# A change to a kernel

A Trainium2 kernel in Tile for eight cores. Each change is traced through the code before it is run; then its result is given, and at the end why.

## The inputs

From the reference program:

~~~python
kernel_name = 'mk_conv_preact_d1_conv_nchw64_6bfd1a'
_drawn_inputs = setup_float32
def setup_float32(seed: int = 0):
    np.random.seed(seed)
    _w = jnp.asarray
    def _rec_inputs():
        import jax
        import jax.numpy as jnp
        _gk = jax.random.key(0)
        x = -0.000125 + 0.9999 * jax.random.normal(jax.random.fold_in(_gk, 1), (32, 64, 128, 128), jnp.float32)
        return x
    x = _rec_inputs()
    def _L0_conv_setup():
        import jax, jax.numpy as jnp
        import numpy as np
        B, CIN, COUT = (32, 64, 64)
        H = W = 128
        N_HEADS = 4
        MODES_X, MODES_Y = (64, 512)
        MPX = MODES_X // N_HEADS
        MPY = MODES_Y // N_HEADS
        WY = MPY // 2 + 1
        key = jax.random.key(0)
        k1, k2, k3 = jax.random.split(key, 3)
        x = jax.random.normal(k1, (B, CIN, H, W), dtype=jnp.float32)
        weights_real = jax.random.normal(k2, (N_HEADS, CIN, COUT, MPX, WY), dtype=jnp.float32) * 0.01
        weights_imag = jax.random.normal(k3, (N_HEADS, CIN, COUT, MPX, WY), dtype=jnp.float32) * 0.01
        bias = jnp.zeros((COUT, 1, 1), dtype=jnp.float32)
        return {'x': x, 'weights_real': weights_real, 'weights_imag': weights_imag, 'bias': bias}
    _L0_conv_all = _L0_conv_setup()
    _L0_conv_in = {k: v for k, v in _L0_conv_all.items() if k in ('weights_real', 'weights_imag', 'bias', )}
    del _L0_conv_all
    return {
        "x": x,
        "L0_conv_weights_real": _L0_conv_in["weights_real"],
        "L0_conv_weights_imag": _L0_conv_in["weights_imag"],
        "L0_conv_bias": _L0_conv_in["bias"],
    }
def setup_float32(seed=0):
    import zlib
    import numpy as np
    out = dict(_drawn_inputs(seed))
    spreads = {'L0_conv_bias': (0.0, 0.1)}
    factors = {}
    for name, (base, spread) in spreads.items():
        noise = np.random.default_rng([zlib.crc32(name.encode()), seed]).standard_normal(out[name].shape)
        drawn = base * np.exp(spread * noise) if base else spread * noise
        out[name] = jnp.asarray(drawn.astype(out[name].dtype))
    for name, factor in factors.items():
        out[name] = (out[name] * factor).astype(out[name].dtype)
    return out
def setup_inputs():
    return {k: jnp.asarray(v).astype(jnp.bfloat16) for k, v in setup_float32(0).items()}
~~~

## The kernel

This version passes the check below.

~~~python
import numpy as np
import ml_dtypes
from concourse import mybir
from concourse.libnrt import PhysicalAddress, get_dma_mask_from_physical, logical_to_physical_core_id
DT = mybir.dt.bfloat16
F32 = mybir.dt.float32
ALU = mybir.AluOpType
ACTF = mybir.ActivationFunctionType
GROUPS = [list(range(8))]
NB = 4
OD, OC, OS, ON, OP, OT, OG, OH, NCST = 0, 256, 321, 386, 452, 580, 836, 964, 1092
def input_shard_spec():
    return {
        "x": (("core_a", "core_b", "hbm"), None, None, None),
        "L0_conv_weights_real": (("core_a", "core_b"), None, None, "hbm", None),
        "L0_conv_weights_imag": (("core_a", "core_b"), None, None, "hbm", None),
    }
def _constants():
    s = 1.0 / np.sqrt(128.0)
    n = np.arange(128)
    c = np.zeros((128, NCST), np.float64)
    kx = np.arange(64)
    for q in range(2):
        h = 2 * (n % 64) + q
        phi = 2 * np.pi * ((h[:, None] * kx[None, :]) % 128) / 128
        blk = np.stack([np.cos(phi), -np.sin(phi)], axis=-1)
        c[:, OD + 128 * q : OD + 128 * (q + 1)] = s * blk.reshape(128, 128)
    ky = np.arange(65)
    th = 2 * np.pi * ((n[:, None] * ky[None, :]) % 128) / 128
    C, S = np.cos(th), np.sin(th)
    C[:, 64], S[:, 64] = 0.0, (-1.0) ** n
    c[:, OC : OC + 65] = s * C
    c[:, OS : OS + 65] = s * S
    c[:, ON : ON + 65] = -s * C
    for i in range(64):
        c[64 + i, OP + i] = -1.0
        c[i, OP + 64 + i] = 1.0
    for r in range(128):
        c[r, OT + r] = 1.0
        if r % 2 == 1:
            c[r, OT + 128 + r - 1] = -1.0
        else:
            c[r, OT + 128 + r + 1] = 1.0
    k = np.arange(64)
    a = np.where(k == 0, 1.0, 2.0)
    c[0:64, OG : OG + 128] = s * a[:, None] * np.cos(2 * np.pi * ((k[:, None] * n[None, :]) % 128) / 128)
    k = np.arange(1, 64)
    c[64:127, OG : OG + 128] = s * 2.0 * np.sin(2 * np.pi * ((k[:, None] * n[None, :]) % 128) / 128)
    c[127, OG : OG + 128] = s * (-1.0) ** n
    for kk in range(128):
        kxh, R, g, cc = kk // 64, (kk // 8) % 8, (kk // 2) % 4, kk % 2
        kxx = 8 * R + 4 * kxh + g
        for q in range(2):
            h = 2 * np.arange(64) + q
            phi = 2 * np.pi * ((h * kxx) % 128) / 128
            c[kk, OH + 64 * q : OH + 64 * (q + 1)] = s * (np.cos(phi) if cc == 0 else -np.sin(phi))
    f = np.zeros((128, 193), np.float32)
    f[:, 0:128] = 1.0
    sel = ((n % 64) // 2)[:, None] == np.arange(32)[None, :]
    f[:, 128:160] = sel
    f[:, 160:192] = sel
    f[:, 192] = np.where(n < 64, 128.0, 0.0)
    return c.astype(ml_dtypes.bfloat16), f
def kernel(tc, ins, outs):
    nc = tc.nc
    Pool = mybir.EngineType.Pool
    x, wr, wi, bias = ins["x"], ins["L0_conv_weights_real"], ins["L0_conv_weights_imag"], ins["L0_conv_bias"]
    out = outs[0]
    cst_np, f_np = _constants()
    cst_d = nc.inline_tensor(cst_np, name="cst_d")
    f_d = nc.inline_tensor(f_np, name="f_d")
    pid = nc.sync.partition_id()
    def mm(o, l, r, start=True, stop=True):
        nc.tensor.matmul(o, l, r, start=start, stop=stop, skip_group_check=True)
    with (
        tc.sbuf_pool(name="one", bufs=1) as one,
        tc.sbuf_pool(name="two", bufs=2) as two,
        tc.sbuf_pool(name="xp", bufs=8) as xp,
        tc.psum_pool(name="ps", bufs=4) as pp,
    ):
        cst = one.tile([128, NCST], DT, name="cst")
        fst = one.tile([128, 193], F32, name="fst")
        bia = one.tile([1, 64], DT, name="bia")
        bia128 = one.tile([1, 64], DT, name="bia128")
        W = one.tile([128, 64, 8, 65], DT, name="W")
        Yr = one.tile([128, 2, 2, 65, 32], DT, name="Yr")
        lnd = one.tile([128, 3, 7168], DT, name="lnd")
        land = [lnd[:, i, :].rearrange("p (r c f) -> p r c f", r=7, c=4) for i in range(3)]
        early = lnd[:].rearrange("p a b -> p (a b)")[:, 7168:]
        nc.scalar.dma_start(out=cst[:], in_=cst_d[:, :])
        nc.scalar.dma_start(out=fst[:], in_=f_d[:, :])
        nc.scalar.dma_start(out=bia[:], in_=bias[:, :, :].rearrange("c a b -> (a b) c"))
        nc.vector.tensor_scalar_mul(bia128[:], bia[:], 128.0)
        xt = {}
        def load_x(b, t):
            xx = xp.tile([128, 8, 2, 128], DT, name="xx")
            nc.sync.dma_start(
                out=xx[:].rearrange("k i q w -> k i (q w)"),
                in_=x[b, 16 * t : 16 * t + 16].flatten().rearrange("(i k f) -> k i f", k=128, f=256),
            )
            xt[b, t] = xx
        def load_w(oh):
            for c, w in enumerate((wr, wi)):
                nc.sync.dma_start(
                    out=W[64 * c : 64 * c + 64, 32 * oh : 32 * oh + 32].rearrange("i o m f -> i (o m f)"),
                    in_=w[0, :, 32 * oh : 32 * oh + 32].rearrange("i o m f -> i (o m f)"),
                )
        def stage1(b, t, j, A, bst):
            xx = xt[b, t]
            for g in (j // 2, j // 2 + 1):
                nc.vector.bn_stats(bst[:, 4 * t + g, :], xx[:, 2 * g : 2 * g + 2].rearrange("k i q w -> k (q w) i"))
            ps = pp.tile([128, 2, 512], F32, name="ps")
            for i in range(4):
                for q in range(2):
                    for p in range(2):
                        mm(
                            ps[:, p, 128 * i : 128 * i + 128],
                            xx[64 * p : 64 * p + 64, j + i, q, :],
                            cst[64 * p : 64 * p + 64, OD + 128 * q : OD + 128 * q + 128],
                            start=q == 0,
                            stop=q == 1,
                        )
            ch = 8 * t + j
            dst = A.rearrange("w m (c p) -> w p c m", p=2)[:, :, ch : ch + 4, :]
            src = ps[:].rearrange("w p (i m) -> w p i m", i=4)
            if j == 0 and b == 0:
                nc.vector.tensor_copy(dst, src)
            else:
                nc.scalar.copy(dst, src)
        def stats(bst):
            T = two.tile([128, 2, 32], F32, name="T")
            v = bst[:].rearrange("p g (e s) -> p g e s", e=2)
            sq = T[:, 1, :].rearrange("p (g e) -> p g e", e=2)
            nc.vector.tensor_copy(T[:, 0, :].rearrange("p (g e) -> p g e", e=2), v[:, :, :, 1])
            nc.vector.tensor_tensor(sq, v[:, :, :, 1], v[:, :, :, 1], ALU.mult)
            nc.vector.scalar_tensor_tensor(sq, sq, 256.0, v[:, :, :, 2], ALU.mult, ALU.add)
            ps = pp.tile([128, 2, 512], F32, name="ps")
            mm(ps[:, 0, 0:64], fst[:, 0:128], T[:].rearrange("p s g -> p (s g)"))
            pr = two.tile([128, 2, 32], F32, name="pr")
            nc.vector.tensor_tensor(
                pr[:], ps[:, 0, 0:64].rearrange("p (s g) -> p s g", s=2),
                fst[:, 128:192].rearrange("p (s g) -> p s g", s=2), ALU.mult,
            )
            st = two.tile([128, 6], F32, name="st6")
            nc.vector.tensor_reduce(st[:, 0:2], pr[:], mybir.AxisListType.X, ALU.add)
            nc.vector.tensor_scalar_mul(st[:, 0:1], st[:, 0:1], 1.0 / 128.0)
            nc.vector.tensor_tensor(st[:, 2:3], st[:, 0:1], st[:, 0:1], ALU.mult)
            nc.vector.scalar_tensor_tensor(st[:, 3:4], st[:, 1:2], 1.0 / 32768.0, st[:, 2:3], ALU.mult, ALU.subtract)
            nc.vector.tensor_scalar(st[:, 3:4], st[:, 3:4], 0.0, 1e-5, ALU.max, ALU.add)
            nc.scalar.activation(st[:, 3:4], st[:, 3:4], ACTF.Sqrt)
            nc.vector.reciprocal(st[:, 4:5], st[:, 3:4])
            nc.vector.tensor_tensor(st[:, 5:6], st[:, 0:1], fst[:, 192:193], ALU.mult)
            return st
        def stage2(A, st, Xs, s):
            if True:
                ps = pp.tile([128, 2, 512], F32, name="ps")
                for k in range(8):
                    o = ps[:, k // 4, 65 * (k % 4) : 65 * (k % 4) + 65]
                    re, im = A[:, 2 * (8 * s + k), :], A[:, 2 * (8 * s + k) + 1, :]
                    mm(o[0:64], re, cst[:, OC : OC + 65], stop=False)
                    mm(o[64:128], re, cst[:, OS : OS + 65], stop=False)
                    mm(o[0:64], im, cst[:, OS : OS + 65], start=False)
                    mm(o[64:128], im, cst[:, ON : ON + 65], start=False)
                src = ps[:, :, 0:260]
                dst = Xs[:, s, :].rearrange("p (a f) -> p a f", a=2)
                if s % 2 == 0:
                    nc.scalar.mul(dst, src, st[:, 4:5])
                else:
                    nc.vector.tensor_scalar_mul(dst, src, st[:, 4:5])
                if s == 0:
                    nc.vector.tensor_scalar(
                        Xs[:, 0, 0:1], ps[:, 0, 0:1], st[:, 5:6], st[:, 4:5], ALU.subtract, ALU.mult
                    )
        def a2a1(Xs, Xm):
            with tc.collective(replica_groups=GROUPS, shared_outs=[Xm[:, 0]], sems=1, stream="a") as cc:
                inc = cc.remote_dma_broadcast_einops(
                    Xm[:, 0], Xs, remote_sem=cc.sems[0], rearrange="R p S f -> S p R f"
                )
                cc.wait_inc(cc.sems[0], inc, acquire=[Xm[:, 0]])
        def perm(Xm, i):
            src = Xm[:, 0].rearrange("p r f -> p (r f)")
            dst = Xm[:, 1].rearrange("p r f -> p (r f)")
            if True:
                ps = pp.tile([128, 2, 512], F32, name="ps")
                for j in range(2):
                    lo = 832 * i + 416 * j
                    mm(ps[:, j, 0:416], cst[:, OP : OP + 128], src[:, lo : lo + 416])
                d = dst[:, 832 * i : 832 * i + 832].rearrange("p (a f) -> p a f", a=2)
                if i % 2 == 0:
                    nc.scalar.copy(d, ps[:, :, 0:416])
                else:
                    nc.vector.tensor_copy(d, ps[:, :, 0:416])
        def mix(Xm, kxh, Ym, o0, on, k0):
            xv = Xm[:].rearrange("p c r (e f) -> p (c r e) f", e=2)
            kstep = 1024 // on
            if True:
                kn = min(kstep, 65 - k0)
                ps = pp.tile([128, 2, 512], F32, name="ps")
                psv = ps[:].rearrange("p a (k o) -> p (a k) o", o=on)
                for k in range(kn):
                    for g in range(4):
                        kx = 4 * kxh + g
                        mm(psv[32 * g : 32 * g + 32, k, :], xv[:, :, 65 * g + k0 + k], W[:, o0 : o0 + on, kx, k0 + k])
                a, b = o0 // 32, (o0 + on) // 32
                dst = Ym[:, a:b, k0 : k0 + kn, :]
                src = psv[:, 0:kn, :].rearrange("p k (a o) -> p a k o", o=32)
                if (k0 // kstep) % 2 == 0:
                    nc.vector.tensor_copy(dst, src)
                else:
                    nc.scalar.copy(dst, src)
        def a2a2(Ym, c, kxh, a, b):
            dst = Yr[64 * kxh : 64 * kxh + 64, c % 2, a:b].rearrange("p a k o -> p (a k o)")
            with tc.collective(replica_groups=GROUPS, shared_outs=[dst], sems=1, stream="a") as cc:
                inc = cc.remote_dma_broadcast_einops(
                    dst, Ym[kxh::2, a:b].rearrange("p a k o -> p (a k o)"), remote_sem=cc.sems[0],
                    rearrange="R (g c S) f -> S (R g c) f", sizes={"g": 4, "c": 2},
                )
                cc.wait_inc(cc.sems[0], inc, acquire=[dst])
        def inv_t(c, j):
            ps = pp.tile([128, 2, 512], F32, name="ps")
            for p in range(2):
                for i in range(4):
                    o = 2 * (4 * j + i) + p
                    for sg in range(2):
                        mm(
                            ps[64 * sg : 64 * sg + 64, p, 128 * i : 128 * i + 128],
                            Yr[:, c % 2, o // 32, sg : sg + 64, o % 32],
                            cst[:, OT + 128 * sg : OT + 128 * sg + 128],
                        )
            Yt = two.tile([128, 2, 4, 128], DT, name="Yt")
            nc.scalar.copy(Yt[:].rearrange("k p i m -> k p (i m)"), ps[:])
            bv = bia128[:].rearrange("a (f p) -> a p f", p=2)[:, :, 4 * j : 4 * j + 4]
            nc.vector.tensor_tensor(Yt[0:1, :, :, 0], Yt[0:1, :, :, 0], bv, ALU.add)
            return Yt
        def inv_w(Yt):
            ps = pp.tile([128, 2, 512], F32, name="ps")
            for p in range(2):
                for i in range(4):
                    mm(ps[:, p, 128 * i : 128 * i + 128], Yt[:, p, i, :], cst[:, OG : OG + 128])
            V = two.tile([128, 2, 512], DT, name="V")
            nc.scalar.copy(V[:], ps[:])
            return V
        def inv_h(c, j, V):
            ps = pp.tile([128, 2, 512], F32, name="ps")
            for q in range(2):
                for p in range(2):
                    mm(ps[64 * p : 64 * p + 64, q, :], cst[:, OH + 64 * q : OH + 64 * q + 64], V[:, p, :])
            ot = two.tile([128, 4, 2, 128], DT, name="ot")
            xx = xt[c, j // 2]
            jj = 4 * (j % 2)
            nc.vector.tensor_tensor(
                ot[:], ps[:].rearrange("h q (i w) -> h i q w", i=4), xx[:, jj : jj + 4], ALU.add
            )
            return ot
        def send(c, j, ot, n):
            ld = land[n % 3]
            with tc.collective(
                replica_groups=GROUPS, shared_outs=[ld], sems=1, stream=f"o{n % 2}", alternate_barrier_sems=True
            ) as cc:
                (sem,) = cc.sems
                for arm in tc.SwitchCoreId([Pool], n=128):
                    r = arm.logical % 8
                    tgt = logical_to_physical_core_id(arm.logical - r, arm.node_id_4)
                    if r == 0:
                        inc = 0
                        for q in range(1, 8):
                            src = logical_to_physical_core_id(arm.logical + q, arm.node_id_4)
                            inc += get_dma_mask_from_physical(src, tgt).bit_count()
                        cc.wait_entry_barrier(synchronizes=[])
                        cc.wait_inc(sem, inc, acquire=[ld])
                    else:
                        pa = PhysicalAddress.from_phys(tgt, node_id=arm.node_id_4)
                        cc.remote_dma(
                            ld[:, r - 1], ot[:].rearrange("h c q w -> h c (q w)"), remote_sem=sem,
                            pid=pa.pnc, routing_id=pa.rid,
                            dma_engine_mask=get_dma_mask_from_physical(arm.pa.phys, tgt),
                        )
            with tc.If(pid == 0):
                for r in range(8):
                    nc.sync.dma_start(
                        out=out[NB * r + c, 8 * j : 8 * j + 8].flatten().rearrange("(i k f) -> k i f", k=128, f=256),
                        in_=ot[:].rearrange("k i q w -> k i (q w)") if r == 0 else ld[:, r - 1],
                    )
        tiles = [(b, t) for b in range(NB) for t in range(4)]
        for bt in tiles[:4]:
            load_x(*bt)
        load_w(0)
        for bt in tiles[4:8]:
            load_x(*bt)
        nx = 8
        S = {}
        def s1(c, t, j):
            if t == 0 and j == 0:
                if c == 1:
                    S["A", c] = early[:, 0:8192].rearrange("p (m f) -> p m f", f=64)
                else:
                    S["A", c] = one.tile([128, 128, 64], DT, name="P", tag="P")[:]
                S["bst", c] = two.tile([128, 16, 6], F32, name="bst")
            stage1(c, t, j, S["A", c], S["bst", c])
        def s2(c, s):
            if s == 0:
                S["st", c] = stats(S["bst", c])
                if c == 1:
                    S["Xs", c] = early[:, 8192:12352].rearrange("p (s f) -> p s f", s=8)
                else:
                    S["Xs", c] = two.tile([128, 8, 520], DT, name="Q", tag="Q")[:]
            stage2(S["A", c], S["st", c], S["Xs", c], s)
        def ex1(c):
            S["Xm", c] = one.tile([128, 2, 8, 520], DT, name="Xm", tag="P")
            a2a1(S["Xs", c], S["Xm", c])
        def mx(c, kxh, k0):
            if k0 == 0:
                S["Ym", c, kxh] = two.tile([128, 2, 65, 32], DT, name="Ym", tag="Q")
            mix(S["Xm", c], kxh, S["Ym", c, kxh], 0, 64, k0)
            if k0 == 64:
                a2a2(S["Ym", c, kxh], c, kxh, 0, 2)
        def mx0(oh, kxh, k0):
            mix(S["Xm", 0], kxh, Ym0[kxh], 32 * oh, 32, k0)
            if k0 == 64:
                a2a2(Ym0[kxh], 0, kxh, oh, oh + 1)
        def steps(f, *args):
            return [lambda a=a: f(*a) for a in args]
        def front1(c):
            return steps(s1, *[(c, t, j) for t in range(4) for j in (0, 4)])
        def front2(c):
            return steps(s2, *[(c, s) for s in range(8)])
        def front3(c):
            p = [lambda i=i: perm(S["Xm", c], i) for i in range(5)]
            return p, steps(mx, *[(c, h, k) for h in range(2) for k in range(0, 65, 16)])
        def run(fs):
            for f in fs:
                f()
        run(front1(0))
        run(front2(0))
        ex1(0)
        nc.vector.tensor_copy(W[0:1, 32, 0, 0:1], S["Xm", 0][0:1, 0, 7, 519:520])
        nc.vector.tensor_copy(W[64:65, 32, 0, 0:1], S["Xm", 0][64:65, 0, 7, 519:520])
        load_w(1)
        for i in range(5):
            perm(S["Xm", 0], i)
        Ym0 = [two.tile([128, 2, 65, 32], DT, name="Ym", tag="Q") for _ in range(2)]
        run(steps(mx0, *[(0, h, k) for h in range(2) for k in (0, 32, 64)]))
        run(front1(1))
        run(front2(1))
        plan = {}
        for c in range(NB):
            for j in range(8):
                plan[c, j] = []
        plan[0, 0] = steps(mx0, *[(1, 0, k) for k in (0, 32, 64)])
        plan[0, 1] = steps(mx0, *[(1, 1, k) for k in (0, 32, 64)]) + [lambda: ex1(1)]
        for c in range(1, NB):
            if c > 1:
                f = front1(c)
                plan[c - 2, 6] += f[0:2]
                plan[c - 2, 7] += f[2:5]
                g = front2(c)
                plan[c - 1, 0] += f[5:8] + g[0:1]
                plan[c - 1, 1] += g[1:5]
                plan[c - 1, 2] += g[5:8] + [lambda c=c: ex1(c)]
            p, m = front3(c)
            plan[c - 1, 4] += p + m[0:2]
            plan[c - 1, 5] += m[2:9]
            plan[c - 1, 6] = m[9:10] + plan[c - 1, 6]
        V = inv_w(inv_t(0, 0))
        n = 0
        for c in range(NB):
            for j in range(8):
                todo = plan[c, j]
                k = len(todo)
                ot = inv_h(c, j, V)
                send(c, j, ot, n)
                n += 1
                if j % 2 == 1 and nx < 16:
                    load_x(*tiles[nx])
                    nx += 1
                run(todo[: k // 4])
                if n < 8 * NB:
                    Yt = inv_t(n // 8, n % 8)
                run(todo[k // 4 : k // 2])
                if n < 8 * NB:
                    V = inv_w(Yt)
                run(todo[k // 2 :])
~~~

## The check

Each version is built for the chip and then run in the instruction-level simulator with its race detector on. The run must end, and the outputs must be finite and agree with the reference within bounds. A version can fail by a data race, a semaphore race, a deadlock, NaN or inf, wrong values, a read of memory that it has not written, or a refusal by the build. The simulator fills memory that was never written with NaN and refuses most reads of bytes that still belong to an earlier tile. Tile gives a tile its slot at its first write; tiles of one tag take their slots in the order in which the code first writes them, while other ready work may be reordered; a deadlock over slots is found when the kernel is built.

## Change 1, to the kernel above

~~~diff
--- before.py
+++ after.py
@@ -75,7 +75,7 @@
     with (
         tc.sbuf_pool(name="one", bufs=1) as one,
         tc.sbuf_pool(name="two", bufs=2) as two,
-        tc.sbuf_pool(name="xp", bufs=8) as xp,
+        tc.sbuf_pool(name="xp", bufs=9) as xp,
         tc.psum_pool(name="ps", bufs=4) as pp,
     ):
         cst = one.tile([128, NCST], DT, name="cst")
@@ -83,14 +83,11 @@
         bia = one.tile([1, 64], DT, name="bia")
         bia128 = one.tile([1, 64], DT, name="bia128")
         W = one.tile([128, 64, 8, 65], DT, name="W")
-        Yr = one.tile([128, 2, 2, 65, 32], DT, name="Yr")
+        Yr = one.tile([128, 3, 65, 32], DT, name="Yr")
         lnd = one.tile([128, 3, 7168], DT, name="lnd")
         land = [lnd[:, i, :].rearrange("p (r c f) -> p r c f", r=7, c=4) for i in range(3)]
-        early = lnd[:].rearrange("p a b -> p (a b)")[:, 7168:]
         nc.scalar.dma_start(out=cst[:], in_=cst_d[:, :])
         nc.scalar.dma_start(out=fst[:], in_=f_d[:, :])
-        nc.scalar.dma_start(out=bia[:], in_=bias[:, :, :].rearrange("c a b -> (a b) c"))
-        nc.vector.tensor_scalar_mul(bia128[:], bia[:], 128.0)
         xt = {}
         def load_x(b, t):
             xx = xp.tile([128, 8, 2, 128], DT, name="xx")
@@ -99,11 +96,11 @@
                 in_=x[b, 16 * t : 16 * t + 16].flatten().rearrange("(i k f) -> k i f", k=128, f=256),
             )
             xt[b, t] = xx
-        def load_w(oh):
+        def load_w(a, b):
             for c, w in enumerate((wr, wi)):
                 nc.sync.dma_start(
-                    out=W[64 * c : 64 * c + 64, 32 * oh : 32 * oh + 32].rearrange("i o m f -> i (o m f)"),
-                    in_=w[0, :, 32 * oh : 32 * oh + 32].rearrange("i o m f -> i (o m f)"),
+                    out=W[64 * c : 64 * c + 64, 16 * a : 16 * b].rearrange("i o m f -> i (o m f)"),
+                    in_=w[0, :, 16 * a : 16 * b].rearrange("i o m f -> i (o m f)"),
                 )
         def stage1(b, t, j, A, bst):
             xx = xt[b, t]
@@ -123,7 +120,7 @@
             ch = 8 * t + j
             dst = A.rearrange("w m (c p) -> w p c m", p=2)[:, :, ch : ch + 4, :]
             src = ps[:].rearrange("w p (i m) -> w p i m", i=4)
-            if j == 0 and b == 0:
+            if b == 0 and (t, j) == (3, 4):
                 nc.vector.tensor_copy(dst, src)
             else:
                 nc.scalar.copy(dst, src)
@@ -208,14 +205,19 @@
                     nc.vector.tensor_copy(dst, src)
                 else:
                     nc.scalar.copy(dst, src)
-        def a2a2(Ym, c, kxh, a, b):
-            dst = Yr[64 * kxh : 64 * kxh + 64, c % 2, a:b].rearrange("p a k o -> p (a k o)")
-            with tc.collective(replica_groups=GROUPS, shared_outs=[dst], sems=1, stream="a") as cc:
-                inc = cc.remote_dma_broadcast_einops(
-                    dst, Ym[kxh::2, a:b].rearrange("p a k o -> p (a k o)"), remote_sem=cc.sems[0],
-                    rearrange="R (g c S) f -> S (R g c) f", sizes={"g": 4, "c": 2},
-                )
-                cc.wait_inc(cc.sems[0], inc, acquire=[dst])
+        def a2a2(Ym, c, ohs):
+            flat = "p k o -> p (k o)"
+            dsts = [Yr[:, (2 * c + oh) % 3].rearrange(flat) for oh in ohs]
+            with tc.collective(replica_groups=GROUPS, shared_outs=dsts, sems=len(ohs), stream="a") as cc:
+                incs = [0] * len(ohs)
+                for i, oh in enumerate(ohs):
+                    for kxh in range(2):
+                        incs[i] += cc.remote_dma_broadcast_einops(
+                            dsts[i][64 * kxh : 64 * kxh + 64], Ym[kxh][kxh::2, oh].rearrange(flat),
+                            remote_sem=cc.sems[i], rearrange="R (g c S) f -> S (R g c) f", sizes={"g": 4, "c": 2},
+                        )
+                for i in range(len(ohs)):
+                    cc.wait_inc(cc.sems[i], incs[i], acquire=[dsts[i]])
         def inv_t(c, j):
             ps = pp.tile([128, 2, 512], F32, name="ps")
             for p in range(2):
@@ -224,7 +226,7 @@
                     for sg in range(2):
                         mm(
                             ps[64 * sg : 64 * sg + 64, p, 128 * i : 128 * i + 128],
-                            Yr[:, c % 2, o // 32, sg : sg + 64, o % 32],
+                            Yr[:, (2 * c + o // 32) % 3, sg : sg + 64, o % 32],
                             cst[:, OT + 128 * sg : OT + 128 * sg + 128],
                         )
             Yt = two.tile([128, 2, 4, 128], DT, name="Yt")
@@ -284,26 +286,19 @@
         tiles = [(b, t) for b in range(NB) for t in range(4)]
         for bt in tiles[:4]:
             load_x(*bt)
-        load_w(0)
-        for bt in tiles[4:8]:
-            load_x(*bt)
-        nx = 8
+        load_w(0, 2)
+        nc.scalar.dma_start(out=bia[:], in_=bias[:, :, :].rearrange("c a b -> (a b) c"))
+        nx = 9
         S = {}
         def s1(c, t, j):
             if t == 0 and j == 0:
-                if c == 1:
-                    S["A", c] = early[:, 0:8192].rearrange("p (m f) -> p m f", f=64)
-                else:
-                    S["A", c] = one.tile([128, 128, 64], DT, name="P", tag="P")[:]
+                S["A", c] = one.tile([128, 128, 64], DT, name="P", tag="P")[:]
                 S["bst", c] = two.tile([128, 16, 6], F32, name="bst")
             stage1(c, t, j, S["A", c], S["bst", c])
         def s2(c, s):
             if s == 0:
                 S["st", c] = stats(S["bst", c])
-                if c == 1:
-                    S["Xs", c] = early[:, 8192:12352].rearrange("p (s f) -> p s f", s=8)
-                else:
-                    S["Xs", c] = two.tile([128, 8, 520], DT, name="Q", tag="Q")[:]
+                S["Xs", c] = two.tile([128, 8, 520], DT, name="Q", tag="Q")[:]
             stage2(S["A", c], S["st", c], S["Xs", c], s)
         def ex1(c):
             S["Xm", c] = one.tile([128, 2, 8, 520], DT, name="Xm", tag="P")
@@ -312,12 +307,12 @@
             if k0 == 0:
                 S["Ym", c, kxh] = two.tile([128, 2, 65, 32], DT, name="Ym", tag="Q")
             mix(S["Xm", c], kxh, S["Ym", c, kxh], 0, 64, k0)
-            if k0 == 64:
-                a2a2(S["Ym", c, kxh], c, kxh, 0, 2)
+            if k0 == 64 and kxh == 1:
+                a2a2([S["Ym", c, 0], S["Ym", c, 1]], c, [0, 1])
         def mx0(oh, kxh, k0):
             mix(S["Xm", 0], kxh, Ym0[kxh], 32 * oh, 32, k0)
-            if k0 == 64:
-                a2a2(Ym0[kxh], 0, kxh, oh, oh + 1)
+            if k0 == 64 and kxh == 1:
+                a2a2(Ym0, 0, [oh])
         def steps(f, *args):
             return [lambda a=a: f(*a) for a in args]
         def front1(c):
@@ -333,34 +328,46 @@
         run(front1(0))
         run(front2(0))
         ex1(0)
-        nc.vector.tensor_copy(W[0:1, 32, 0, 0:1], S["Xm", 0][0:1, 0, 7, 519:520])
-        nc.vector.tensor_copy(W[64:65, 32, 0, 0:1], S["Xm", 0][64:65, 0, 7, 519:520])
-        load_w(1)
+        for i in (0, 64):
+            nc.vector.tensor_copy(W[i : i + 1, 32, 0, 0:1], S["Xm", 0][i : i + 1, 0, 7, 519:520])
+        load_w(2, 3)
+        nc.vector.tensor_scalar_mul(bia128[:], bia[:], 128.0)
         for i in range(5):
             perm(S["Xm", 0], i)
         Ym0 = [two.tile([128, 2, 65, 32], DT, name="Ym", tag="Q") for _ in range(2)]
         run(steps(mx0, *[(0, h, k) for h in range(2) for k in (0, 32, 64)]))
-        run(front1(1))
-        run(front2(1))
+        for i in (0, 64):
+            nc.vector.tensor_copy(W[i : i + 1, 48, 0, 0:1], Yr[i : i + 1, 0, 64, 31:32])
+        load_w(3, 4)
+        for bt in tiles[4:9]:
+            load_x(*bt)
         plan = {}
-        for c in range(NB):
+        for c in range(-1, NB):
             for j in range(8):
                 plan[c, j] = []
         plan[0, 0] = steps(mx0, *[(1, 0, k) for k in (0, 32, 64)])
-        plan[0, 1] = steps(mx0, *[(1, 1, k) for k in (0, 32, 64)]) + [lambda: ex1(1)]
-        for c in range(1, NB):
-            if c > 1:
-                f = front1(c)
-                plan[c - 2, 6] += f[0:2]
-                plan[c - 2, 7] += f[2:5]
-                g = front2(c)
-                plan[c - 1, 0] += f[5:8] + g[0:1]
-                plan[c - 1, 1] += g[1:5]
-                plan[c - 1, 2] += g[5:8] + [lambda c=c: ex1(c)]
-            p, m = front3(c)
-            plan[c - 1, 4] += p + m[0:2]
-            plan[c - 1, 5] += m[2:9]
-            plan[c - 1, 6] = m[9:10] + plan[c - 1, 6]
+        plan[0, 1] = steps(mx0, *[(1, 1, k) for k in (0, 32, 64)])
+        f, g, (p, m) = front1(1), front2(1), front3(1)
+        plan[0, 1] += f[0:2]
+        plan[0, 2] = f[2:8] + g[0:2]
+        plan[0, 3] = g[2:8] + [lambda: ex1(1)]
+        plan[0, 5] = p + m[0:3]
+        plan[0, 6] = m[3:10]
+        for c in range(2, NB):
+            f, g, (p, m) = front1(c), front2(c), front3(c)
+            if c == 2:
+                plan[0, 7] += f[0:2]
+                plan[1, 0] += f[2:6]
+                plan[1, 1] += f[6:8] + g[0:3]
+                plan[1, 2] += g[3:8] + [lambda c=c: ex1(c)]
+            else:
+                plan[c - 2, 5] += f[0:4]
+                plan[c - 2, 6] += f[4:6]
+                plan[c - 2, 7] += f[6:8] + g[0:2]
+                plan[c - 1, 0] += g[2:8] + [lambda c=c: ex1(c)]
+            e = 4 if c == 2 else 3
+            plan[c - 1, e] += p + m[0:3]
+            plan[c - 1, e + 1] += m[3:10]
         V = inv_w(inv_t(0, 0))
         n = 0
         for c in range(NB):
~~~

### Trace

1. The hunks, in order.
 - `xp` goes from 8 to 9 bufs.
 - `Yr` goes from [128,2,2,65,32] to [128,3,65,32]. The view `early` of `lnd` goes. The `bia` load and the `bia128` multiply move later.
 - `load_w(a, b)` takes 16-row ranges of `W`.
 - The stage-1 PSUM copy goes to Vector only for b=0, (t,j)=(3,4).
 - `a2a2` sends both `kxh` halves in one collective, with one semaphore per `oh`, into `Yr` third `(2c+oh)%3`. `inv_t` reads by the same formula.
 - x tiles 4..8 load late, and `nx = 9`.
 - `A` and `Xs` of c=1 now use tags `P` and `Q`. `mx` and `mx0` call `a2a2` only at kxh=1.
 - `W` row 48 gets a gate copy that reads `Yr`. The plan is rebuilt, and `front1(1)`/`front2(1)` move into the loop.

2. Space. `Yr` goes from 16640 to 12480 bytes per partition (-4160), and `xp` gains 4096. Is the total near the limit? In bytes:
 - cst 2184, fst 772, bia and bia128 256 with padding, W 66560, Yr 12480, lnd 43008, tag P 16640: 141900.
 - T 512, pr 512, st6 64, Q 16640, bst 768, Yt, V and ot 12288: 30784.
 - xp 36864.
 The sum is 209548 against about 208 KiB, 64 less than before. It fits.

3. x tiles. Tiles 0..3 and 4..8 fill nine slots with no wait. Tile 9 is loaded at (0,1), after `inv_h(0,1)`, the last reader of tile 0. Tiles 10, 11 and 12 come at (0,3), (0,5) and (0,7), after the last reads of tiles 1, 2 and 3. Tiles 13, 14 and 15 come at (1,1), (1,3) and (1,5), after tiles 4, 5 and 6. Is each loaded before stage 1 needs it?
 - c=1 reads 4..7 at (0,1) and (0,2).
 - c=2 reads 8 at (0,7), 9 and 10 at (1,0), 11 at (1,1).
 - c=3 reads 12 and 13 at (1,5), 14 at (1,6), 15 at (1,7).
 In an iteration the load comes before the plan items. Every key exists and no slot wait points forward.

4. `W`. `load_w(0,2)` covers rows 0..31, `load_w(2,3)` 32..47, `load_w(3,4)` 48..63. `mx0(0,...)` reads `W[:, 0:32]`, and `mx0(1,...)` in `plan[0,0]` reads 32:64 after all loads. The gate at row 48 writes `W[i:i+1, 48, 0, 0:1]`, which the load then overwrites, so no gate value survives. Does its source `Yr[i, 0, 64, 31]` have bytes? `run(steps(mx0, (0,h,k)))` ends with `a2a2(Ym0, 0, [0])`, which fills 8*4*2 = 64 partitions in each half with all 2080 elements of third 0. Partitions 0 and 64 are covered. The copy starts source and destination on the same partition and in bf16. Does sync wait in a circle? The SP loads behind the gate wait on a2a2(0), which needs W rows 0..31, Xm and Ym0, none of which comes from a later load. No cycle.

5. Bias. `bia` is loaded before the `bia128` multiply in the text, and `inv_t(0,0)` reads `bia128` only after both. The true dependency is kept.

6. Tag `P`, one slot; the order of first writes is A0, Xm0, A1, Xm1, A2, Xm2, A3, Xm3.
 - Xm0 is last read by `mx0(1,1,64)`, third in `plan[0,1]`; `f[0:2]`, which opens A1, follows it.
 - A1 is last read by g[7] in `plan[0,3]`; `ex1(1)` follows.
 - Xm1 is last read by m[9] in `plan[0,6]`; A2 opens at (0,7).
 - A2 is finished by `g[3:8]` in `plan[1,2]`, then ex1(2).
 - Xm2 is last read in `plan[1,5]`. c=2 appended `m[3:10]` there before c=3 appends `f[0:4]`, so A3 opens after it.
 - A3 ends in `plan[2,0]`, then ex1(3); the readers of Xm3 are at (2,3) and (2,4).
 No tile opens ahead of a predecessor's last reader. Peers write Xm only inside a collective that names `Xm[:, 0]` in shared_outs.

7. Tag `Q`, two slots. Order: Xs0, Ym0[0], Ym0[1], Xs1, Ym(1,0), Ym(1,1), Xs2, and so on. Joining the two halves keeps both Ym alive until the shared send: does a third tile then want a slot? Xs1 opens at g[0] in `plan[0,2]`, after a2a2(0,[1]) in `plan[0,1]`. Ym(1,0) at (0,5) takes the other slot, and Ym(1,1) at m[5] needs Xs1 free, sent by ex1(1) at (0,3). Xs2 opens at (1,1), after a2a2(1) at (0,6). Xs3 opens at (1,7), after a2a2(2) at (1,5). At most two live. No deadlock.

8. `Yr` thirds. c=0 uses 0,1; c=1 uses 2,0; c=2 uses 1,2; c=3 uses 0,1. In iteration (c,j), `inv_t` reads the next j, with `o//32` 0 for j<4 and 1 for j≥4.
 - a2a2(0,[1]) writes third 1 at (0,1); first read is inv_t(0,4) at (0,3).
 - a2a2(1) is the last of 7 items at (0,6) and writes 2 and 0. Third 0 was last read by inv_t(0,3) at (0,2). Third 1, read by inv_t(0,7) in this same iteration, is untouched. inv_t(1,0) at (0,7) reads third 2.
 - a2a2(2) at (1,5) writes 1 and 2: third 1 last read at (0,6), third 2 by inv_t(1,3) at (1,2). Third 0, still needed for inv_t(1,7), is untouched.
 - a2a2(3) at (2,4) writes 0 and 1: third 0 last read at (1,6), third 1 by inv_t(2,3) at (2,2). Third 2 stays for j=4..7.
 Writer and reader agree, and no live third is overwritten.

9. Inside `a2a2`. `Ym[kxh][kxh::2, oh]` is [64,65,32], flattened to [64,2080]; the destination half is [64,2080]. That is the size the old c=0 calls sent. Can a wait on `cc.sems[i]` be met by half the data? `incs[i] +=` sums both broadcasts, and `wait_inc(cc.sems[i], incs[i], ...)` asks for the full count, so only both halves satisfy it. This fits the Trainium skill's DMA page, where only the full increment means landed. Different `oh` use different semaphores. All cores run the same text, so counts match. Handling of one stream whose collectives use one or two semaphores is not printed; nothing shown forbids it.

10. Other items. `lnd` now serves only `land`, whose seven rows core 0 receives before reading them. The stage-1 copy moves between two engines that may both read PSUM, with the same fp32 source and bf16 target. m has 10 entries (2 × 5 values of k0), so `m[0:3]` and `m[3:10]` cover it; every f and g is covered for each c. Keys with c=-1 stay empty. `plan[0,4]` is empty and its slices are too.

11. Weighing. The riskiest new access is the remote write of a2a2(1) into `Yr` third 0 while c=0 is still being inverted. It closes because `Yr[:, (2 * c + o // 32) % 3, ...]` sends the remaining c=0 reads to third 1, and the collective names its thirds in `shared_outs=dsts`. The remaining doubt is the unseen builder code for two semaphores and two broadcasts in one collective. The forecast is a pass.

Verdict before the run: it passes the check (chance of passing: 86 in 100).

### Result

The version passed the check.

## Why change 1 passed

A near version read memory that it had not written, or went out of bounds:

~~~text
concourse.bass_interp.WorkerFailure: Worker process crashed during simulation: 1 (exit code 1), 2 (exit code 1), 3 (exit code 1), 4 (exit code 1), 5 (exit code 1), 6 (exit code 1), 7 (exit code 1), 8 (exit code 1)
Worker 1 raised RuntimeError: Attempt to read data for sbuf tensor Yr_113 (id: 11) accessed memory that's uninitialized
(The other workers' errors are in this exception's `raised`, and on stderr.)
~~~

From that version to this one:

~~~diff
--- before.py
+++ after.py
@@ -349,9 +349,9 @@
         plan[0, 1] = steps(mx0, *[(1, 1, k) for k in (0, 32, 64)])
         f, g, (p, m) = front1(1), front2(1), front3(1)
-        plan[0, 2] = f[0:6]
-        plan[0, 3] = f[6:8] + g[0:4]
-        plan[0, 4] = g[4:8] + [lambda: ex1(1)]
-        plan[0, 6] = p + m[0:5]
-        plan[0, 7] = m[5:10]
+        plan[0, 1] += f[0:2]
+        plan[0, 2] = f[2:8] + g[0:2]
+        plan[0, 3] = g[2:8] + [lambda: ex1(1)]
+        plan[0, 5] = p + m[0:3]
+        plan[0, 6] = m[3:10]
         for c in range(2, NB):
             f, g, (p, m) = front1(c), front2(c), front3(c)
~~~

The riskiest place is the first read of `Yr` third 2. `(2 * c + oh) % 3` gives thirds 0 and 1 for c=0, and 2 and 0 for c=1, so `a2a2` for c=1 is the first to fill third 2 (`a2a2` for c=2 fills it again, at (1,5)). That call is made by `m[9]`, through `if k0 == 64 and kxh == 1`. The first reader, `inv_t(1, 0)`, is issued in iteration (0,7), where n is 8.

`plan[0, 6] = m[3:10]` issues the collective one iteration earlier. Tile therefore records it as the writer, and its `acquire` makes the later read wait.

The near version had `plan[0, 7] = m[5:10]`. With `f[0:2]` appended the list has 7 items, and `run(todo[: k // 4])` runs only one before `inv_t(n // 8, n % 8)`. `m[9]` is the fifth, so the matmuls read third 2 before any write in program order. The message names `Yr_113` as uninitialized. It does not name the reader, but only `inv_t` and the gate copy into `W` row 48 read `Yr`. The gate copy reads third 0 after `a2a2(Ym0, 0, [0])`, and it is the same in both versions, so the reader is those matmuls.

The deciding rule comes from the code's program order: the wait that `acquire` gives can protect a read only if the collective that writes was issued before the read in the code. The reuse of thirds also holds. `a2a2` for c=1 overwrites third 0 at (0,6), after `inv_t(0, 3)` at (0,2), while `inv_t(0, 7)` reads third 1.

On a chip. No chip run of this version is shown, and a pass in the simulator leaves that open.

The trace in hindsight. The forecast was right. Step 8 decided it: it put `a2a2` for c=1 at (0,6) and "inv_t(1,0) at (0,7) reads third 2", which is exactly what the near version broke. Step 11 ranked the reuse of third 0 as riskiest instead; that is sound, but not where the near version failed.

Step 2 is false in "The sum is 209548": `cst` takes 2208 and `fst` 800 once rounded to 32 bytes, so the total is 209600, still under about 208 KiB.

Step 9 rested on unseen builder code for one or two semaphores on stream "a". The run settles that doubt for the checker: the build and the race detector accept it.

To carry over. When a schedule table moves a producer in a software-pipelined loop that interleaves plan items with reads, find the producer's position inside the slices of `todo` and compare it with the read issued in the same iteration, especially for a rotating buffer's first use.
